# Fused perceiver block in raw Bass: placement and ordering of the first batch's router logits inside the pipelined cross-attention loop

A Trainium2 kernel in raw Bass, reviewed for correctness before it was run.

## The reference

~~~python
import numpy as np
import jax
import jax.numpy as jnp
def _softmax(x, axis=-1):
    return jax.nn.softmax(x, axis=axis)
def _gelu(x):
    return jax.nn.gelu(x, approximate=True)
def _silu(x):
    return jax.nn.silu(x)
def _sigmoid(x):
    return jax.nn.sigmoid(x)
def _layernorm(x, axis=-1, eps=1e-05):
    m = jnp.mean(x, axis=axis, keepdims=True)
    v = jnp.var(x, axis=axis, keepdims=True)
    return (x - m) / jnp.sqrt(v + eps)
def _scatter_add(tgt, idx, src, axis=0):
    return tgt.at[idx].add(src)
def _segment_sum(src, seg, n):
    return jax.ops.segment_sum(src, seg, n)
kernel_name = 'mk_perceiver_d1_seqx_r2_06c047'
def setup_inputs(seed: int=0):
    np.random.seed(seed)
    _w = jnp.asarray
    def _rec_inputs():
        import jax
        import jax.numpy as jnp
        _rk = jax.random.key(seed)
        x = 7.22e-05 + 1 * jax.random.normal(jax.random.fold_in(_rk, 1), (2, 128, 512), jnp.float32)
        _lenS = 128 - jax.random.randint(jax.random.fold_in(_rk, 7), (2,), 0, max(1, 128 // 4) + 1, jnp.int32)
        _lenS2 = 2048 - jax.random.randint(jax.random.fold_in(_rk, 8), (2,), 0, max(1, 2048 // 4) + 1, jnp.int32)
        _ctx_1024P = jax.random.normal(jax.random.fold_in(_rk, 11), (2, 16, 512), jnp.float32)
        _ctx_1024c = jax.random.dirichlet(jax.random.fold_in(_rk, 511), 0.3 * jnp.ones((16,), jnp.float32), (2, 2048))
        _ctx_1024t = jnp.einsum('bsk,bkd->bsd', _ctx_1024c, _ctx_1024P)
        _ctx_1024t = _ctx_1024t * jax.lax.rsqrt(jnp.mean(jnp.square(_ctx_1024t)) + 1e-12) * 0.953939
        ctx_1024 = 4.13588e-05 + 0.999923 * (_ctx_1024t + 0.3 * jax.random.normal(jax.random.fold_in(_rk, 611), (2, 2048, 512), jnp.float32))
        return (x, ctx_1024)
    x, ctx_1024 = _rec_inputs()
    def _L0_xattn_setup():
        import jax, jax.numpy as jnp
        import numpy as np
        DIM = 512
        NHEADS = 16
        HEAD_DIM = DIM // NHEADS
        def _split_heads(x):
            B, S, _ = x.shape
            return x.reshape(B, S, NHEADS, HEAD_DIM).transpose(0, 2, 1, 3)
        key = jax.random.key(seed)
        ks = jax.random.split(key, 11)
        B, S = (4, 1024)
        scale = 1.0 / np.sqrt(DIM)
        inp = {'Q': jax.random.normal(ks[0], (B, S, DIM), jnp.float32), 'K': jax.random.normal(ks[1], (B, S, DIM), jnp.float32), 'V': jax.random.normal(ks[2], (B, S, DIM), jnp.float32), 'Wq': jax.random.normal(ks[3], (DIM, DIM), jnp.float32) * scale, 'bq': jnp.zeros((DIM,), jnp.float32), 'Wk': jax.random.normal(ks[4], (DIM, DIM), jnp.float32) * scale, 'bk': jnp.zeros((DIM,), jnp.float32), 'Wv': jax.random.normal(ks[5], (DIM, DIM), jnp.float32) * scale, 'bv': jnp.zeros((DIM,), jnp.float32), 'Wo': jax.random.normal(ks[6], (DIM, DIM), jnp.float32) * scale, 'bo': jnp.zeros((DIM,), jnp.float32)}
        return inp
    _L0_xattn_all = _L0_xattn_setup()
    _L0_xattn_in = {k: v for k, v in _L0_xattn_all.items() if k in ('Wq', 'bq', 'Wk', 'bk', 'Wv', 'bv', 'Wo', 'bo')}
    del _L0_xattn_all
    def _L0_attn_setup():
        import jax, jax.numpy as jnp
        import numpy as np
        LN_EPS = 1e-05
        NUM_HEAD = 16
        key = jax.random.key(seed)
        ks = jax.random.split(key, 10)
        B, S, E = (2, 1024, 512)
        sc = 0.02
        return {'x': jax.random.normal(ks[0], (B, S, E), jnp.float32), 'wq': jax.random.normal(ks[1], (E, E), jnp.float32) * sc, 'bq': jax.random.normal(ks[2], (E,), jnp.float32) * sc, 'wk': jax.random.normal(ks[3], (E, E), jnp.float32) * sc, 'bk': jax.random.normal(ks[4], (E,), jnp.float32) * sc, 'wv': jax.random.normal(ks[5], (E, E), jnp.float32) * sc, 'bv': jax.random.normal(ks[6], (E,), jnp.float32) * sc, 'wo': jax.random.normal(ks[7], (E, E), jnp.float32) * sc, 'bo': jax.random.normal(ks[8], (E,), jnp.float32) * sc, 'gamma': jnp.ones((E,), jnp.float32), 'beta': jnp.zeros((E,), jnp.float32)}
    _L0_attn_all = _L0_attn_setup()
    _L0_attn_in = {k: v for k, v in _L0_attn_all.items() if k in ('wq', 'bq', 'wk', 'bk', 'wv', 'bv', 'wo', 'bo', 'gamma', 'beta')}
    del _L0_attn_all
    def _L0_ffn_setup():
        import jax, jax.numpy as jnp
        import numpy as np
        H = 512
        I = 2048
        E = 4
        LN_EPS = 1e-12
        def _layer_norm(x, gamma, beta, eps=LN_EPS):
            mu = jnp.mean(x, axis=-1, keepdims=True)
            var = jnp.mean(jnp.square(x - mu), axis=-1, keepdims=True)
            return (x - mu) * jax.lax.rsqrt(var + eps) * gamma + beta
        key = jax.random.key(seed)
        ks = jax.random.split(key, 8)
        B, S = (4, 256)
        scale = 0.02
        return {'hidden_states': jax.random.normal(ks[0], (B, S, H), jnp.float32), 'W_router': jax.random.normal(ks[1], (H, E), jnp.float32) * scale, 'W1': jax.random.normal(ks[2], (E, H, I), jnp.float32) * scale, 'b1': jax.random.normal(ks[3], (E, I), jnp.float32) * scale, 'Wo': jax.random.normal(ks[4], (I, H), jnp.float32) * scale, 'bo': jax.random.normal(ks[5], (H,), jnp.float32) * scale, 'ln_gamma': jnp.ones((H,), jnp.float32), 'ln_beta': jnp.zeros((H,), jnp.float32)}
    _L0_ffn_all = _L0_ffn_setup()
    _L0_ffn_in = {k: v for k, v in _L0_ffn_all.items() if k in ('W_router', 'W1', 'b1', 'Wo', 'bo', 'ln_gamma', 'ln_beta')}
    del _L0_ffn_all
    return {'x': x, 'ctx_1024': ctx_1024, 'L0_xattn_Wq': _L0_xattn_in['Wq'], 'L0_xattn_bq': _L0_xattn_in['bq'], 'L0_xattn_Wk': _L0_xattn_in['Wk'], 'L0_xattn_bk': _L0_xattn_in['bk'], 'L0_xattn_Wv': _L0_xattn_in['Wv'], 'L0_xattn_bv': _L0_xattn_in['bv'], 'L0_xattn_Wo': _L0_xattn_in['Wo'], 'L0_xattn_bo': _L0_xattn_in['bo'], 'L0_attn_wq': _L0_attn_in['wq'], 'L0_attn_bq': _L0_attn_in['bq'], 'L0_attn_wk': _L0_attn_in['wk'], 'L0_attn_bk': _L0_attn_in['bk'], 'L0_attn_wv': _L0_attn_in['wv'], 'L0_attn_bv': _L0_attn_in['bv'], 'L0_attn_wo': _L0_attn_in['wo'], 'L0_attn_bo': _L0_attn_in['bo'], 'L0_attn_gamma': _L0_attn_in['gamma'], 'L0_attn_beta': _L0_attn_in['beta'], 'L0_ffn_W_router': _L0_ffn_in['W_router'], 'L0_ffn_W1': _L0_ffn_in['W1'], 'L0_ffn_b1': _L0_ffn_in['b1'], 'L0_ffn_Wo': _L0_ffn_in['Wo'], 'L0_ffn_bo': _L0_ffn_in['bo'], 'L0_ffn_ln_gamma': _L0_ffn_in['ln_gamma'], 'L0_ffn_ln_beta': _L0_ffn_in['ln_beta']}
def reference(x, ctx_1024, L0_xattn_Wq, L0_xattn_bq, L0_xattn_Wk, L0_xattn_bk, L0_xattn_Wv, L0_xattn_bv, L0_xattn_Wo, L0_xattn_bo, L0_attn_wq, L0_attn_bq, L0_attn_wk, L0_attn_bk, L0_attn_wv, L0_attn_bv, L0_attn_wo, L0_attn_bo, L0_attn_gamma, L0_attn_beta, L0_ffn_W_router, L0_ffn_W1, L0_ffn_b1, L0_ffn_Wo, L0_ffn_bo, L0_ffn_ln_gamma, L0_ffn_ln_beta):
    import jax
    import jax.numpy as jnp
    def _L0_xattn_ref(Q, K, V, Wq, bq, Wk, bk, Wv, bv, Wo, bo):
        import jax, jax.numpy as jnp
        import numpy as np
        DIM = 512
        NHEADS = 16
        HEAD_DIM = DIM // NHEADS
        def _split_heads(x):
            B, S, _ = x.shape
            return x.reshape(B, S, NHEADS, HEAD_DIM).transpose(0, 2, 1, 3)
        q = _split_heads(Q @ Wq + bq)
        k = _split_heads(K @ Wk + bk)
        v = _split_heads(V @ Wv + bv)
        scores = jnp.einsum('bhqd,bhkd->bhqk', q, k) / np.sqrt(HEAD_DIM)
        attn = jax.nn.softmax(scores, axis=-1)
        out = jnp.einsum('bhqk,bhkd->bhqd', attn, v)
        B, H, S, hd = out.shape
        out = out.transpose(0, 2, 1, 3).reshape(B, S, H * hd)
        return out @ Wo + bo
    def _L0_attn_ref(x, wq, bq, wk, bk, wv, bv, wo, bo, gamma, beta):
        import jax, jax.numpy as jnp
        import numpy as np
        LN_EPS = 1e-05
        NUM_HEAD = 16
        B, S, E = x.shape
        H = NUM_HEAD
        D = E // H
        Q = x @ wq + bq
        K = x @ wk + bk
        V = x @ wv + bv
        Q = Q.reshape(B * H, S, D)
        K = K.reshape(B * H, S, D)
        V = V.reshape(B * H, S, D)
        scores = jnp.einsum('bqd,bkd->bqk', Q, K) / jnp.sqrt(jnp.float32(D))
        attn = jax.nn.softmax(scores, axis=-1)
        ctx = jnp.einsum('bqk,bkd->bqd', attn, V)
        ctx = ctx.reshape(B, S, E)
        out = ctx @ wo + bo
        out = out + x
        mu = jnp.mean(out, axis=-1, keepdims=True)
        var = jnp.var(out, axis=-1, keepdims=True)
        out = (out - mu) * jax.lax.rsqrt(var + LN_EPS) * gamma + beta
        return out
    def _L0_ffn_ref(hidden_states, W_router, W1, b1, Wo, bo, ln_gamma, ln_beta):
        import jax, jax.numpy as jnp
        import numpy as np
        H = 512
        I = 2048
        E = 4
        LN_EPS = 1e-12
        def _layer_norm(x, gamma, beta, eps=LN_EPS):
            mu = jnp.mean(x, axis=-1, keepdims=True)
            var = jnp.mean(jnp.square(x - mu), axis=-1, keepdims=True)
            return (x - mu) * jax.lax.rsqrt(var + eps) * gamma + beta
        B, S, _ = hidden_states.shape
        x = hidden_states.reshape(-1, H)
        logits = x @ W_router
        expert_idx = jnp.argmax(logits, axis=-1)
        h = jnp.einsum('th,ehi->tei', x, W1) + b1
        h = jax.nn.gelu(h, approximate=False)
        onehot = jax.nn.one_hot(expert_idx, E, dtype=x.dtype)
        intermediate = jnp.einsum('te,tei->ti', onehot, h)
        y = intermediate @ Wo + bo + x
        y = _layer_norm(y, ln_gamma, ln_beta)
        return y.reshape(B, S, H)
    x = x + _L0_xattn_ref(_layernorm(x, axis=-1), ctx_1024, ctx_1024, L0_xattn_Wq, L0_xattn_bq, L0_xattn_Wk, L0_xattn_bk, L0_xattn_Wv, L0_xattn_bv, L0_xattn_Wo, L0_xattn_bo)
    x = x + _L0_attn_ref(_layernorm(x, axis=-1), L0_attn_wq, L0_attn_bq, L0_attn_wk, L0_attn_bk, L0_attn_wv, L0_attn_bv, L0_attn_wo, L0_attn_bo, L0_attn_gamma, L0_attn_beta)
    x = x + _L0_ffn_ref(_layernorm(x, axis=-1), L0_ffn_W_router, L0_ffn_W1, L0_ffn_b1, L0_ffn_Wo, L0_ffn_bo, L0_ffn_ln_gamma, L0_ffn_ln_beta)
    return x
_drawn_inputs = setup_inputs
def setup_inputs(seed=0):
    import zlib
    import numpy as np
    out = dict(_drawn_inputs(seed))
    spreads = {'L0_xattn_bq': (0.0, 0.375),
     'L0_xattn_bk': (0.0, 0.8),
     'L0_xattn_bv': (0.0, 0.1),
     'L0_xattn_bo': (0.0, 0.1),
     'L0_attn_gamma': (1.0, 0.2),
     'L0_attn_beta': (0.0, 0.1),
     'L0_ffn_ln_gamma': (1.0, 0.2),
     'L0_ffn_ln_beta': (0.0, 0.1)}
    factors = {'L0_attn_wq': 8.0,
     'L0_attn_bq': 8.0,
     'L0_attn_wk': 8.0,
     'L0_attn_bk': 8.0,
     'L0_attn_wv': 3.668,
     'L0_attn_bv': 8.0,
     'L0_attn_wo': 3.634,
     'L0_attn_bo': 5.115,
     'L0_ffn_b1': 8.0,
     'L0_ffn_bo': 8.0}
    for name, (base, spread) in spreads.items():
        noise = np.random.default_rng([zlib.crc32(name.encode()), seed]).standard_normal(out[name].shape)
        drawn = base * np.exp(spread * noise) if base else spread * noise
        out[name] = jnp.asarray(drawn.astype(out[name].dtype))
    for name, factor in factors.items():
        out[name] = (out[name] * factor).astype(out[name].dtype)
    return out
~~~

## The kernel before

This version failed with a data race:

~~~text
PsumBankConflict: PSUM bank conflict (core 0): Activation READ(ps) and the earlier PE WRITE(ps) both use PSUM bank 7, partitions 0-31, and nothing orders them: the earlier instruction is PE instruction #1792 and engine Activation is only synchronized with PE instructions through #1788. Two engines may not access one 2048-byte PSUM bank within the same 32-partition quadrant at the same time, reads included and whether or not their bytes overlap (here partitions 0-127 on PE and 0-127 on Activation): the bank is one single-ported RAM per partition and the hardware does not arbitrate. On trn2 the NEFF runs to completion and NRT reports TRAINIUM_NC_ERROR_TYPE_PSUM_COLLISION (NRT_EXEC_COMPLETED_WITH_ERR, code 1004), a colliding read can return corrupted data and a colliding Activation or DVE write is mostly dropped; measured for every pairing of a PE write, an Activation read or write and a DVE read or write in one block, clean across quadrants and across banks. Order the two with a semaphore wait, or put them on different banks. (neuron-cc's scheduler fences such pairs, in a pass concourse does not run; Tile serializes the accesses to each PSUM bank.)
Prior Instruction I-4445 :  PE Matmult out=[dt.float32@ps_set+3840:[[4096, 128], [1, 4]]] in=[dt.float32@small_77_set+273:[[384, 128], [1, 4]], dt.float32@qT_72_set+768:[[1024, 128], [1, 128]]] start_tensor_calc=False stop_tensor_calc=True tile_size=(128, 128) tile_position=(0, 0)  update:S[logit_mm]++1
[cut]
~~~

Parts that the change does not touch are left out, as marked.

~~~python
from contextlib import ExitStack
import concourse.bass as bass
from concourse import mybir
F32 = mybir.dt.float32
F32R = mybir.dt.float32r
ALU = mybir.AluOpType
ACT = mybir.ActivationFunctionType
AX = mybir.AxisListType
P = 128
KB = 1024
EPS = 1e-5
EPS_FFN = 1e-12
def perceiver_block(nc, a, out):
    B, T, D = a["x"].shape
    S = a["ctxT"].shape[0] // B * a["ctxT"].shape[3]
    H = 16
    DH = D // H
    KT = D // P
    HPG = P // DH
    G = H // HPG
    CH = a["ctxT"].shape[3]
    C = S // CH
    JT = CH // P
    NKT = S // P
    TOK = B * T
    E = a["W_router"].shape[2]
    I = a["W1"].shape[2]
    IT = I // P
    IC = I // CH
    NW1 = E * KT
    SCALE = float(DH) ** -0.5
    NH2 = B * H
    TPH = T // H
    G2 = NH2 // HPG
    assert G == JT and T == P and TPH * H == P and KT == G and IC * B == 8
    with ExitStack() as ctx:
        base = -(-nc.sbuf_base // 32) * 32
        ctx.enter_context(nc.sbuf_tensor("arena", [P, (207 * KB) // 4], F32))
        def at(name, shape, dtype, kb):
            return nc.alloc_sbuf_tensor_at(name, shape, dtype, offset=base + int(kb * KB))
        def sem(name):
            return ctx.enter_context(nc.semaphore(name))
# ... lines 43 to 51 left out
        V = at("V", [P, NKT, D], F32, 96)
        Pm = at("Pm", [P, HPG, S], F32, 128)
        PT = at("PT", [P, 2, HPG, JT, T], F32, 160)
# ... lines 55 to 59 left out
        RT = at("RT", [P, T], F32, 204.5)
# ... lines 61 to 84 left out
        PT2 = pair("PT2", [P, HPG, G, P], F32, 168, 136)
        rden = [yT[0], at("rden_1", [P, KT, P], F32, 144)]
        cN = [wkA[:, :, 0:P], at("cN_1", [P, KT, P], F32, 146)]
        cT = [wkB[:, :, 0:P], at("cT_1", [P, KT, P], F32, 158)]
        mask = [wkA[:, :, 0:P], at("mask_1", [P, E, P], F32, 52)]
        u = pair("u", [P, D], F32, 22, 182)
        ohT = pair("ohT", [E, P], F32, 22, 54)
        rows = at("rows", [P, 3, D], F32, 16)
        rowsF = at("rowsF", [P, 3, D], F32, 176)
        z = at("z", [P, NW1, T], F32, 24)
        yTH = at("yTH", [P, KT, T], F32R, 48)
        yTL = at("yTL", [P, KT, T], F32R, 50)
        zH = at("zH", [P, NW1, T], F32R, 32)
        zL = at("zL", [P, NW1, T], F32R, 40)
        RING = 4
        w1raw = [at(f"w1raw{i}", [P, I], F32, 64 + 8 * i) for i in range(RING)]
        w1H = [at(f"w1H{i}", [P, I], F32R, 128 + 16 * i) for i in range(2)]
        w1L = [at(f"w1L{i}", [P, I], F32R, 136 + 16 * i) for i in range(2)]
        b1raw = at("b1raw", [E, I], F32, 160)
        hid = pair("hid", [P, I], F32, 0, 168)
        hidT = pair("hidT", [P, IT, T], F32, 8, 56)
        uo = [at("uo_0", [P, D], F32, 24), u[1]]
        col = [0]
        def cols(n):
            col[0] += n
            assert col[0] <= 384
            return small[:, col[0] - n:col[0]]
        NLN = 5 * B
        stats = cols(NLN * 6).rearrange("p (n s) -> p n s", n=NLN)
        meanvar = cols(NLN * 2).rearrange("p (n s) -> p n s", n=NLN)
        vareps = cols(NLN)
        rstd = cols(NLN)
        minus_half = cols(1)
        bqs = cols(G)
        bias3 = cols(3 * G).rearrange("p (k g) -> p k g", k=3)
        mx = cols(2 * HPG * C).rearrange("p (k h c) -> p k h c", k=2, h=HPG)
        den = cols(B * H).rearrange("p (n h) -> p n h", h=HPG)
        recip = cols(HPG)
        mx2 = cols(NH2)
        b2 = cols(3 * KT).rearrange("p (k m) -> p k m", k=3)
        logit = cols(B * E).rearrange("p (b e) -> p b e", b=B)
        lmax = cols(B)
        order = cols(E)
        rank = cols(B * E).rearrange("p (b e) -> p b e", b=B)
        rmax = cols(B)
        onehot = cols(B * E).rearrange("p (b e) -> p b e", b=B)
        wr = cols(KT * E).rearrange("p (k e) -> p k e", k=KT)
        ones = cols(DH)
        ps = ctx.enter_context(nc.psum_tensor("ps", [P, 8, CH], F32))
        T_BANKS = (4, 5)
        K_BANK, PV_BANK = 6, 7
        SPARE = K_BANK
        QKV_BANKS = [(0, 1, SPARE), (4, 5, SPARE)]
        O2_BANKS = (SPARE, 7)
        XT_BANKS = (SPARE, 4)
        LOGIT_BANKS = (PV_BANK, 5)
        MASK_BANKS = (SPARE, 6)
        OH_BANKS = (SPARE, 5)
        LN2, LN3, LN4, LN5 = (2, 5), (3, 6), (4, 7), (8, 9)
        NP = B * G
        NV = C * JT
        HALF = KT // 2
        WARM = 14
        NOT_YET = 3.0e38
        x_in, wq_in, wk_in, bias_in = (sem(n) for n in ("x_in", "wq_in", "wk_in", "bias_in"))
        raw_in = [sem(f"raw_in{c}") for c in range(C)]
        raw0_in = [sem(f"raw0_in{h}") for h in range(2)]
        wv_half_in = [sem(f"wv_half_in{h}") for h in range(2)]
        wk_rest_in, wk_rest_hi, wk_rest_split, ctx0_hi = (
            sem(n) for n in ("wk_rest_in", "wk_rest_hi", "wk_rest_split", "ctx0_hi"))
        def each(name):
            return [sem(f"{name}_{b}") for b in range(B)]
        xbo_in, b2_in, wr_in, wS_in, wo1_in, rows_in, rowsF_in, b1_in, woF_in, x_added = (
            sem(n) for n in ("xbo_in", "b2_in", "wr_in", "wS_in", "wo1_in", "rows_in", "rowsF_in", "b1_in", "woF_in", "x_added"))
        qkv1_in = [sem(f"qkv1_in{k}") for k in range(3)]
        w1_in = [sem(f"w1_in{i}") for i in range(RING)]
        ident_done, half_done = sem("ident_done"), sem("half_done")
        var_done, rstd_done, norm_done = sem("var_done"), sem("rstd_done"), sem("norm_done")
        xT_mm, xT_done, q_mm, q_done = sem("xT_mm"), sem("xT_done"), sem("q_mm"), sem("q_done")
        wk_split, wv_hi, wv_split, bq_scaled = sem("wk_split"), sem("wv_hi"), sem("wv_split"), sem("bq_scaled")
        ctx_hi, ctx_split, ctx_hi1, ctx_split1 = sem("ctx_hi"), sem("ctx_split"), sem("ctx_hi1"), sem("ctx_split1")
        k_mm, k_done = sem("k_mm"), sem("k_done")
        v_mm, v_act, v_dve = sem("v_mm"), sem("v_act"), sem("v_dve")
        s_mm, s_done = sem("s_mm"), sem("s_done")
        exp_done, t_mm = sem("exp_done"), sem("t_mm")
        pt_act, pt_dve = sem("pt_act"), sem("pt_dve")
        pv_mm, rexp_done, r_mm, r_copied, o_done = (
            sem(n) for n in ("pv_mm", "rexp_done", "r_mm", "r_copied", "o_done"))
        dve_step = sem("dve_step")
        wo_mm, yT_mm, yT_done, qkv_mm = sem("wo_mm"), sem("yT_mm"), sem("yT_done"), each("qkv_mm")
        qF_ready, kF_ready, vF_ready = each("qF_ready"), each("kF_ready"), each("vF_ready")
        q2_dve, k2_dve, k2_act, v2_dve, v2_act = each("q2_dve"), each("k2_dve"), each("k2_act"), each("v2_dve"), each("v2_act")
        s2_mm, sub2_done, exp2_done, p2T_mm, pt2_act = (
            sem("s2_mm"), each("sub2_done"), each("exp2_done"), each("p2T_mm"), each("pt2_act"))
        v2T_mm, v2_ready, pv2_mm, rden_ready, cN_ready = (
            sem("v2T_mm"), sem("v2_ready"), sem("pv2_mm"), sem("rden_ready"), sem("cN_ready"))
        cT_dve, cT_act, o2_mm, u_done = each("cT_dve"), each("cT_act"), sem("o2_mm"), sem("u_done")
        x2T_mm, x2T_done, logit_mm, logit_done, z_ready = (
            sem("x2T_mm"), sem("x2T_done"), sem("logit_mm"), sem("logit_done"), sem("z_ready"))
        mask_mm, mask_done, ohT_mm, ohT_ready = sem("mask_mm"), sem("mask_done"), sem("ohT_mm"), sem("ohT_ready")
        ones_ready, z0_done, yT_hi, yT_lo, z1_split = (
            sem(n) for n in ("ones_ready", "z0_done", "yT_hi", "yT_lo", "z1_split"))
        first_tile, w1_hi, w1_split, w1_tile = (sem(n) for n in ("first_tile", "w1_hi", "w1_split", "w1_tile"))
        w1_mm, gelu_done, hT_mm, hT_act, hT_dve = each("w1_mm"), each("gelu_done"), each("hT_mm"), each("hT_act"), each("hT_dve")
        f_mm, out_ready, stored = sem("f_mm"), sem("out_ready"), sem("stored")
        block = ctx.enter_context(nc.Block())
        @block.sync
        def _(sp):
            sp.dma_start(wk_raw[:, :, 0:P], a["xWk"][:, :, 0:P]).then_inc(wk_in, 16)
            for h in range(2):
                k = slice(HALF * h, HALF * (h + 1))
# ... lines 196 to 279 left out
        def _(act):
# ... lines 281 to 294 left out
            def exponentials(p, i):
                act.wait_ge(s_done, (p * C + C - 1) * HPG + i + 1)
                act.activation(Pm[:, i, :], Pm[:, i, :], ACT.Exp, bias=mx[:, p % 2, i, C - 1:C], scale=-1.0,
                               accum_out=den[:, p, i:i + 1]).then_inc(exp_done, 1)
# ... lines 299 to 304 left out
            def reciprocals_T(p):
                act.wait_ge(r_mm, p + 1)
                if p:
                    act.wait_ge(o_done, 2 * p)
                act.copy(RT[:], ps[:, PV_BANK, P:2 * P]).then_inc(r_copied, 1)
            for j in (0, 2):
                values(0, 0, j)
# ... lines 312 to 454 left out
        def _(dve):
# ... lines 456 to 468 left out
            def split(c):
# ... lines 470 to 472 left out
                dve.tensor_tensor(ctxL[c][:], raw[c][:], ctxH[c][:].bitcast(F32), ALU.subtract).then_inc(ctx_split, 1)
            def keys(p, c):
                n = p * C + c
                dve.wait_ge(k_mm, n + 1)
# ... lines 477 to 486 left out
            def negative_scores(p, c):
                for i in range(HPG):
# ... lines 489 to 492 left out
                    if c:
                        dve.wait_ge(s_done, n - HPG + 1)
                    dve.tensor_scalar(Pm[:, i, c * CH:(c + 1) * CH], ps[:, i, :], -1.0,
                                      mx[:, p % 2, i, c - 1:c] if c else NOT_YET, ALU.mult, ALU.min,
                                      accum_out=mx[:, p % 2, i, c:c + 1]).then_inc(s_done, 1)
            def probs_T(p, c):
                dve.wait_ge(t_mm, (p * C + c) * HPG + HPG)
# ... lines 500 to 503 left out
            def reciprocals(p):
# ... lines 505 to 509 left out
                dve.tensor_copy(rexp[:], recip.rearrange("p (h o) -> p h o", o=1).to_broadcast([P, HPG, DH]))\
                   .then_inc(rexp_done, 1)
            def outputs(p):
                b, g = divmod(p, G)
                dst = attnT[:, g, b * T:(b + 1) * T]
                dve.wait_ge(r_copied, p + 1)
                dve.wait_ge(pv_mm, C * (p + 1))
                dve.tensor_tensor(dst, ps[:, PV_BANK, 0:T], RT[:], ALU.mult).then_inc(o_done, 1)
                dve.wait_ge(o_done, 2 * p + 1)
                dve.tensor_scalar(dst, dst, bias3[:, 2, g:g + 1], None, ALU.add).then_inc(o_done, 1)
# ... lines 520 to 533 left out
            dve.wait_ge(bias_in, 16)
            keys(0, 0)
            dve.tensor_scalar(bqs, bias3[:, 0, :], SCALE, None, ALU.mult).then_inc(bq_scaled, 1)
            dve.wait_ge(x_in, 16)
# ... lines 538 to 545 left out
            for c in range(1, C):
                keys(0, c)
                if c + 1 < C:
                    split(c + 1)
# ... lines 550 to 614 left out
            def logits(b):
                dve.wait_ge(logit_mm, b + 1)
                dve.tensor_copy(logit[:, b, :], ps[:, LOGIT_BANKS[b], 2 * P:2 * P + E]).then_inc(logit_done, 1)
            def router(b):
                one = slice(b, b + 1)
                wide = lambda t: t[:, one].to_broadcast([P, E])
                dve.wait_ge(half_done, 1 + E)
                dve.wait_ge(logit_done, b + 1)
                step(dve.tensor_reduce(lmax[:, one], logit[:, b, :], AX.X, ALU.max))
                step(dve.tensor_tensor(rank[:, b, :], logit[:, b, :], wide(lmax), ALU.is_ge))
                step(dve.tensor_tensor(rank[:, b, :], rank[:, b, :], order, ALU.mult))
                step(dve.tensor_reduce(rmax[:, one], rank[:, b, :], AX.X, ALU.max))
                dve.tensor_tensor(onehot[:, b, :], rank[:, b, :], wide(rmax), ALU.is_equal).then_inc(z_ready, 1)
            def onehots_T(b):
                dve.wait_ge(ohT_mm, b + 1)
                dve.tensor_copy(ohT[b][:], ps[0:E, OH_BANKS[b], 0:P]).then_inc(ohT_ready, 1)
            def masked(dst, src, b, e, sem_out):
                dve.tensor_tensor(dst[:, KT * e:KT * (e + 1), :], src, mask[b][:, e:e + 1, :].to_broadcast([P, KT, T]),
                                  ALU.mult).then_inc(sem_out, 1)
            def ffn_residual(b):
                dve.wait_ge(rowsF_in, 3 * 16)
                dve.wait_ge(norm_done, LN4[b] + 1)
                step(dve.tensor_tensor(y[b][:], y[b][:], split4(rowF["bo"]), ALU.add))
                step(dve.tensor_tensor(xb[b], xb[b], rowF["beta"], ALU.add))
            def hidden_T(b, c):
                dve.wait_ge(hT_mm[b], c + 1)
                dve.tensor_copy(hidT[b][:, 4 * c:4 * c + 4, :].rearrange("p k t -> p (k t)"), ps[:, 4 * b + c, :])\
                   .then_inc(hT_dve[b], 1)
            def finish(b):
                t = uo[b][:]
                dve.wait_ge(f_mm, b + 1)
                step(dve.tensor_tensor(split4(t), split4(ps[:, b, :]), y[b][:], ALU.add))
                statistics(t, EPS_FFN, LN5[b])
                normalize(t, t, LN5[b])
                dve.wait_ge(norm_done, LN5[b] + 1)
                step(dve.tensor_tensor(t, t, rowF["gamma"], ALU.mult))
                dve.tensor_tensor(t, xb[b], t, ALU.add).then_inc(out_ready, 1)
            def alongside(p, at_point):
                if p == 1 and at_point == "keys1":
                    dve.wait_ge(xbo_in, 16)
                    dve.wait_ge(norm_done, B)
                    for b in range(B):
                        dve.tensor_tensor(xb[b], xb[b], xbo[:], ALU.add).then_inc(x_added, 1)
                    dve.wait_ge(x_added, B)
                if p == G + 1 and at_point == "keys0":
                    denominators2(0)
                if p == G + 1 and at_point == "keys1":
                    outputs2(0)
                    outputs2_T(0, 0)
                    outputs2_T(0, 1)
                if p == G + 1 and at_point == 0:
                    outputs2_T(0, 2)
                    outputs2_T(0, 3)
                if p == G + 1 and at_point == 1:
                    residual2(0)
                if p == G + 1 and at_point == 3:
                    added_output2(0)
                if p == G + 2 and at_point == "keys0":
                    statistics(u[0][:], EPS, LN3[0])
                if p == G + 2 and at_point == "keys1":
                    normalized2(0)
                if p == G + 2 and at_point == 0:
                    statistics(xb[0], EPS, LN4[0])
                if p == G + 2 and at_point == 1:
                    normalize(split4(xb[0]), y[0][:], LN4[0])
                if p == G + 3 and at_point == "before outputs":
                    logits(0)
                if p == G + 3 and at_point == "keys1":
                    router(0)
                if p == G + 3 and at_point == 3:
                    dve.wait_ge(mask_done, 1)
                    for e in range(E):
                        masked(z, yT[0][:], 0, e, z0_done)
                if p == G + 4 and at_point == 0:
                    onehots_T(0)
            for p in range(1, NP + 1):
                late = p >= 2 and p != G + 1
                if late:
                    reciprocals(p - 2)
                if p < NP:
                    keys(p, 0)
                    alongside(p, "keys0")
                    keys(p, 1)
                if late:
                    alongside(p, "before outputs")
                    outputs(p - 2)
                alongside(p, "keys1")
                if p < NP:
                    keys(p, 2)
                for c in range(C):
                    probs_T(p - 1, c)
                    if p < NP:
                        negative_scores(p, c)
                        if c == 1:
                            keys(p, 3)
                    alongside(p, c)
                if p == G:
                    reciprocals(p - 1)
                    outputs(p - 1)
                    while_values(1)
                    added_attention(0)
                    while_values(3)
                    queries2(0)
                    while_values(5)
                    keys2(0)
                    while_values(7)
                    values2(0, 0)
                    while_values(9)
                    for i in range(HPG - 1):
                        softmax2(0, i)
                    while_values(11)
                    softmax2(0, HPG - 1)
                    values2(0, 1)
                    while_values(13)
                    while_values(15)
            reciprocals(NP - 1)
            outputs(NP - 1)
            added_attention(1)
            residual2(1)
            queries2(1)
            keys2(1)
            values2(1, 0)
            for i in range(HPG):
                softmax2(1, i)
            values2(1, 1)
            denominators2(1)
            outputs2(1)
            outputs2_T(1, 0)
            outputs2_T(1, 1)
            ffn_residual(0)
            added_output2(1)
            statistics(u[1][:], EPS, LN3[1])
            normalized2(1)
            statistics(xb[1], EPS, LN4[1])
            normalize(split4(xb[1]), y[1][:], LN4[1])
            logits(1)
            router(1)
            dve.wait_ge(yT_hi, 1)
            dve.tensor_tensor(yTL[:], split4(ps[:, XT_BANKS[1], :]), yTH[:].bitcast(F32), ALU.subtract).then_inc(yT_lo, 1)
            onehots_T(1)
# ... lines 755 to 766 left out
                dve.tensor_tensor(w1L[n % 2][:], w1raw[(NW1 + n) % RING][:], w1H[n % 2][:].bitcast(F32),
                                  ALU.subtract).then_inc(w1_split, 1)
                if n in (1, 2, 4):
                    masked_both({1: 1, 2: 2, 4: 3}[n])
                if n == 3:
                    hidden_T(0, 1)
                    hidden_T(0, 3)
                if n == 5:
                    ffn_residual(1)
            finish(0)
            hidden_T(1, 1)
            hidden_T(1, 3)
            finish(1)
        @block.tensor
        def _(pe):
            def transposes(blocks, bank, sem_out):
                for k, block_k in enumerate(blocks):
                    last = pe.transpose(ps[:, bank, k * T:(k + 1) * T], block_k, ident[:])
                last.then_inc(sem_out, 1)
            def product(dst, pairs):
                for n, (l, r) in enumerate(pairs):
                    mm = pe.matmul(dst, l, r, start=(n == 0), stop=(n == len(pairs) - 1))
                return mm
            def keys(p, c):
                b, g = divmod(p, G)
                if b:
                    pe.wait_ge(ctx_split1, c + 1)
                else:
                    pe.wait_ge(ctx_split, c + 2)
                if p * C + c:
                    pe.wait_ge(k_done, p * C + c)
                if p * C + c == C:
                    pe.wait_ge(wk_rest_split, 1)
                f = slice(g * P, (g + 1) * P)
                product(ps[:, K_BANK, :], [(w[:, k, f], t[:, k, :]) for k in range(KT)
                                           for w, t in ((wkH, ctxH[c]), (wkL, ctxH[c]), (wkH, ctxL[c]))]).then_inc(k_mm, 1)
            def values(b, c, j):
                n = (b * C + c) * JT + j
                if j % 2 == 0 and n > 1:
                    pe.wait_ge(v_act, n // 2)
                if j % 2 and n > 1:
                    pe.wait_ge(v_dve, n // 2)
                if b and c == 0 and j < 2:
                    pe.wait_ge(pt_act, 3 * C * G)
                    pe.wait_ge(pt_dve, C * G)
                t = slice(j * P, (j + 1) * P)
                product(ps[:, T_BANKS[j % 2], :], [(l[:, k, t], w[:, k, :]) for k in range(KT)
                                                   for l, w in ((ctxH[c], wvH), (ctxH[c], wvL), (ctxL[c], wvH))])\
                    .then_inc(v_mm, 1)
            def scores(p, c):
                n = p * C + c
                b, g = divmod(p, G)
                pe.wait_ge(k_done, n + 1)
                if p == G + 1 and c == 0:
                    pe.wait_ge(cN_ready, 1)
                for i in range(HPG):
                    q = slice(DH * i, DH * (i + 1))
                    if n:
                        pe.wait_ge(s_done, (n - 1) * HPG + i + 1)
                    pe.matmul(ps[:, i, :], qT[q, g, b * T:(b + 1) * T], Kr[q, c, :], start=True, stop=True)\
                        .then_inc(s_mm, 1)
            def probs_T(p, c, i):
                pe.wait_ge(exp_done, HPG * p + i + 1)
                n = p * C + c
                if i == 0 and n:
                    pe.wait_ge(pt_act, 3 * n)
                if i == 1 and n:
                    pe.wait_ge(pt_dve, n)
                if i >= 2:
                    pe.wait_ge(pt_act, 3 * n + i - 1)
                for j in range(JT):
                    last = pe.transpose(ps[:, T_BANKS[i % 2], j * P:(j + 1) * P],
                                        Pm[:, i, c * CH + j * P:c * CH + (j + 1) * P], ident[:])
                last.then_inc(t_mm, 1)
            def weighted_values(p, c):
                n = p * C + c
                pe.wait_ge(pt_act, 3 * (n + 1))
                pe.wait_ge(pt_dve, n + 1)
                if c == 0 and p:
                    pe.wait_ge(o_done, 2 * p)
                g = p % G
                for j in range(JT):
                    for i in range(HPG):
                        q = slice(DH * i, DH * (i + 1))
                        last = pe.matmul(ps[q, PV_BANK, 0:T], V[:, c * JT + j, (HPG * g + i) * DH:(HPG * g + i + 1) * DH],
                                         PT[:, c % 2, i, j, :], start=(c == 0 and j == 0),
                                         stop=(c == C - 1 and j == JT - 1))
                last.then_inc(pv_mm, 1)
            def reciprocals_T(p):
                pe.wait_ge(rexp_done, 2 * (p + 1))
                pe.matmul(ps[:, PV_BANK, P:2 * P], rexp[:].rearrange("p h d -> p (h d)"), ident[:],
                          start=True, stop=True).then_inc(r_mm, 1)
            pe.wait_ge(ident_done, 2)
            for n in range(WARM):
                pe.matmul(ps[:, PV_BANK, 0:P], ident[:], ident[:], start=True, stop=True)
            pe.wait_ge(wk_split, 1)
            for k in range(KT):
                if k % HALF == 0:
                    pe.wait_ge(ctx_split, k // HALF + 1)
                for n, (w, t) in enumerate(((wkH, ctxH[0]), (wkL, ctxH[0]), (wkH, ctxL[0]))):
                    last = pe.matmul(ps[:, K_BANK, :], w[:, k, 0:P], t[:, k, :], start=(k == 0 and n == 0),
                                     stop=(k == KT - 1 and n == 2))
            last.then_inc(k_mm, 1)
            pe.wait_ge(wv_split, 2)
            for j in range(JT):
                values(0, 0, j)
            for b in range(B):
                pe.wait_ge(norm_done, b + 1)
                transposes([xn[:, b, k * P:(k + 1) * P] for k in range(KT)], b, xT_mm)
            pe.wait_ge(xT_done, B)
            pe.wait_ge(wq_in, 16)
# ... lines 878 to 882 left out
            for c in range(1, C):
                keys(0, c)
                for j in range(JT):
                    values(0, c, j)
# ... lines 887 to 903 left out
            def features(b, k):
# ... lines 905 to 909 left out
                else:
                    pe.wait_ge(wS_in, 16 * (k + 2))
                    pe.wait_ge(s_done, (G + 1) * C * HPG)
                w = w1_qkv[k] if b else wS
                for m in range(KT):
                    last = product(ps[:, QKV_BANKS[b][k], m * T:(m + 1) * T],
                                   [(w[:, kt, m * P:(m + 1) * P], yT[b][:, kt, :]) for kt in range(KT)])
                last.then_inc(qkv_mm[b], 1)
            def scores2(b):
                pe.wait_ge(q2_dve[b], HPG * HPG)
                pe.wait_ge(k2_dve[b], (HPG - 1) * HPG)
                pe.wait_ge(k2_act[b], HPG)
                pe.wait_ge(vF_ready[b], KT)
                for g in range(G):
                    for i in range(HPG):
                        q = slice(DH * i, DH * (i + 1))
                        last = pe.matmul(ps[:, 4 * b + i, g * P:(g + 1) * P],
                                         QT2[b][q, g, :, :].rearrange("p t c -> p (t c)"),
                                         KT2[b][q, g, :, :].rearrange("p t c -> p (t c)"), start=True, stop=True)
                last.then_inc(s2_mm, 1)
            def probs2_T(b, i):
                pe.wait_ge(exp2_done[b], i + 1)
                for g in range(G):
                    last = pe.transpose(ps[:, 4 * b + i, g * P:(g + 1) * P], P2[b][:, i, g, :], ident[:])
                last.then_inc(p2T_mm[b], 1)
            def values2_T(b):
                pe.wait_ge(v2_dve[b], 2 * HPG)
                pe.wait_ge(v2_act[b], 2 * HPG)
                pe.wait_ge(pt2_act[b], 1)
                transposes([VT2[b][:, g, :, :].rearrange("p t c -> p (t c)") for g in range(G)], 4 * b, v2T_mm)
            def outputs2(b):
                pe.wait_ge(ones_ready, 1)
                pe.wait_ge(v2_ready, b + 1)
                pe.wait_ge(pt2_act[b], HPG)
                for g in range(G):
                    for i in range(HPG):
                        q = slice(DH * i, DH * (i + 1))
                        pe.matmul(ps[q, 4 * b + 1, g * P:(g + 1) * P], V2[b][:, g, DH * i:DH * (i + 1)],
                                  PT2[b][:, i, g, :], start=True, stop=True)
                for g in range(G):
                    for i in range(HPG):
                        q = slice(DH * i, DH * (i + 1))
                        last = pe.matmul(ps[q, 4 * b + 2, g * P:(g + 1) * P], ones, PT2[b][:, i, g, :],
                                         start=True, stop=True)
                last.then_inc(pv2_mm, 1)
            def attention2_out(b):
                pe.wait_ge(wS_in, 16 * 5)
                pe.wait_ge(cT_dve[b], HPG * (2 if b else HPG))
                if b:
                    pe.wait_ge(cT_act[b], 2 * HPG)
                else:
                    pe.wait_ge(k_done, C * (G + 2))
                product(ps[:, O2_BANKS[b], :], [(cT[b][:, k, :], wS[:, k, :]) for k in range(KT)]).then_inc(o2_mm, 1)
            def normalized_T(b):
                pe.wait_ge(norm_done, LN4[b] + 1)
                if not b:
                    pe.wait_ge(k_done, C * (G + 3))
                transposes([y[b][:, k, :] for k in range(KT)], XT_BANKS[b], x2T_mm)
            def logits(b):
                pe.wait_ge(wr_in, 16)
                pe.wait_ge(x2T_done, b + 1)
                product(ps[:, LOGIT_BANKS[b], 2 * P:2 * P + E], [(yT[b][:, k, :], wr[:, k, :]) for k in range(KT)])\
                    .then_inc(logit_mm, 1)
            def masks(b):
                pe.wait_ge(z_ready, b + 1)
                if not b:
                    pe.wait_ge(k_done, C * NP)
                for e in range(E):
                    last = pe.matmul(ps[:, MASK_BANKS[b], e * T:(e + 1) * T], onehot[:, b, e:e + 1].to_broadcast([P, P]),
                                     ident[:], start=True, stop=True)
                last.then_inc(mask_mm, 1)
            def onehots_T(b):
                if not b:
                    pe.wait_ge(mask_done, b + 1)
                pe.transpose(ps[0:E, OH_BANKS[b], 0:P], onehot[:, b, :], ident[:]).then_inc(ohT_mm, 1)
            def first_experts(n):
                if n == 0:
                    pe.wait_ge(s_done, NP * C * HPG)
                pe.wait_ge(z0_done, n // KT + 1)
                pe.wait_ge(w1_in[n % RING], 16 * (n // RING + 1))
                for c in range(IC // B):
                    last = pe.matmul(ps[:, c, :], z[:, n, :], w1raw[n % RING][:, c * CH:(c + 1) * CH],
                                     start=(n == 0), stop=False)
                last.then_inc(first_tile, 1)
            def expert_bias(b):
                pe.wait_ge(b1_in, 16)
                pe.wait_ge(ohT_ready, b + 1)
                for c in range(IC // B):
                    pe.matmul(ps[:, 4 * b + c, :], ohT[b][:], b1raw[:, c * CH:(c + 1) * CH], start=False, stop=True)\
                        .then_inc(w1_mm[b], 1)
            def second_experts(n):
                if n == 0:
                    pe.wait_ge(ohT_ready, 2)
                    pe.wait_ge(mask_done, 2)
                    pe.wait_ge(yT_lo, 1)
                pe.wait_ge(z1_split, 2 * (n // KT + 1))
                pe.wait_ge(w1_split, n + 1)
                wH, wL = w1H[n % 2], w1L[n % 2]
                for c in range(IC // B):
                    cc = slice(c * CH, (c + 1) * CH)
                    dst = ps[:, 4 + c, :]
                    pe.matmul(dst, zH[:, n, :], wH[:, cc], start=(n == 0), stop=False)
                    pe.matmul(dst, zH[:, n, :], wL[:, cc], start=False, stop=False)
                    last = pe.matmul(dst, zL[:, n, :], wH[:, cc], start=False, stop=False)
                last.then_inc(w1_tile, 1)
            def hidden_T(b, c):
                pe.wait_ge(gelu_done[b], c + 1)
                transposes([hid[b][:, (4 * c + k) * P:(4 * c + k + 1) * P] for k in range(KT)], 4 * b + c, hT_mm[b])
            def ffn_out(b, c):
                pe.wait_ge(woF_in, 16 * KT)
                if c == 0 and b:
                    pe.wait_ge(hT_dve[0], 1)
                pe.wait_ge(hT_dve[b] if c % 2 else hT_act[b], c // 2 + 1)
                for k in range(KT * c, KT * (c + 1)):
                    last = pe.matmul(ps[:, b, :], hidT[b][:, k, :], woF[:, k, :], start=(k == 0), stop=(k == IT - 1))
                if c == KT - 1:
                    last.then_inc(f_mm, 1)
            for p in range(1, NP + 1):
                more = p < NP
                late = p >= 2 and p != G + 1
                if p == NP:
                    onehots_T(0)
                    first_experts(0)
                if more:
                    if p == G + 2:
                        pe.wait_ge(u_done, 1)
                    if p == G + 3:
                        pe.wait_ge(x2T_done, 1)
                    keys(p, 0)
                if late:
                    weighted_values(p - 2, C - 1)
                    reciprocals_T(p - 2)
                if p == G + 3:
                    logits(0)
                if more:
                    keys(p, 1)
                if p == 1 or p == G + 1:
                    pe.wait_ge(v_act, p // G * 2 * C + 2 * C)
                    pe.wait_ge(v_dve, p // G * 2 * C + 2 * C)
                for c in range(C):
                    if p == G + 1 and c == 3:
                        attention2_out(0)
                    if p == G + 2 and c == 3:
                        normalized_T(0)
                    if p == G + 3 and c == 3:
                        masks(0)
                    probs_T(p - 1, c, 0)
                    probs_T(p - 1, c, 1)
                    if c == 0 and more:
                        keys(p, 2)
                    if c == 0 and p == NP:
                        first_experts(1)
                    if c:
                        weighted_values(p - 1, c - 1)
                    probs_T(p - 1, c, 2)
                    probs_T(p - 1, c, 3)
                    if more:
                        scores(p, c)
                        if c == 1:
                            keys(p, 3)
                if p == G:
                    weighted_values(p - 1, C - 1)
                    reciprocals_T(p - 1)
                    while_values(0)
                    while_values(1)
                    attention_out(0)
                    while_values(2)
                    while_values(3)
                    tokens_T(0)
                    while_values(4)
                    features(0, 0)
                    while_values(5)
                    while_values(6)
                    features(0, 1)
                    while_values(7)
                    while_values(8)
                    features(0, 2)
                    while_values(9)
                    scores2(0)
                    while_values(10)
                    while_values(11)
                    probs2_T(0, 0)
                    probs2_T(0, 1)
                    while_values(12)
                    probs2_T(0, 2)
                    probs2_T(0, 3)
                    while_values(13)
                    values2_T(0)
                    while_values(14)
                    outputs2(0)
                    while_values(15)
# ... lines 1101 to 1145 left out
ROWS = ("L0_xattn_bo", "L0_attn_bo", "L0_attn_beta", "L0_attn_gamma",
        "L0_ffn_bo", "L0_ffn_ln_beta", "L0_ffn_ln_gamma")
def kernel(**inputs):
# ... lines 1149 to 1152 left out
    B, T, D = v["x"].shape
    CH = 512
# ... lines 1155 to 1171 left out
    for name, t in laid.items():
        t = np.ascontiguousarray(t)
        arrays["in_" + name] = t
        aps[name] = nc.dram_tensor("in_" + name, t.shape, mybir.dt.from_np(t.dtype), kind="ExternalInput").ap()
    out = nc.dram_tensor("out_dram", (B, T, D), F32, kind="ExternalOutput").ap()
# ... lines 1177 to 1180 left out
~~~

## The change

The first batch's router logits are computed while the second batch's cross-attention is still running, so they need a PSUM bank that is free for a short time. The change moves them from the weighted-value bank to score bank 0, in the gap between the last scores of trip `G + 2` and the first scores of trip `G + 3`. PE enters the gap by waiting on `s_done` and leaves it by waiting on `logit_done`. DVE copies the logits out after `outputs(p - 2)` and runs the router one step later, still ahead of the masks.

~~~diff
--- before.py
+++ after.py
@@ -136,9 +136,9 @@
         SPARE = K_BANK
         QKV_BANKS = [(0, 1, SPARE), (4, 5, SPARE)]
         O2_BANKS = (SPARE, 7)
         XT_BANKS = (SPARE, 4)
-        LOGIT_BANKS = (PV_BANK, 5)
+        LOGIT_BANKS = (0, 5)
         MASK_BANKS = (SPARE, 6)
         OH_BANKS = (SPARE, 5)
         LN2, LN3, LN4, LN5 = (2, 5), (3, 6), (4, 7), (8, 9)
         NP = B * G
@@ -676,11 +676,11 @@
                 if p == G + 2 and at_point == 0:
                     statistics(xb[0], EPS, LN4[0])
                 if p == G + 2 and at_point == 1:
                     normalize(split4(xb[0]), y[0][:], LN4[0])
-                if p == G + 3 and at_point == "before outputs":
+                if p == G + 3 and at_point == "keys1":
                     logits(0)
-                if p == G + 3 and at_point == "keys1":
+                if p == G + 3 and at_point == 0:
                     router(0)
                 if p == G + 3 and at_point == 3:
                     dve.wait_ge(mask_done, 1)
                     for e in range(E):
@@ -695,9 +695,8 @@
                     keys(p, 0)
                     alongside(p, "keys0")
                     keys(p, 1)
                 if late:
-                    alongside(p, "before outputs")
                     outputs(p - 2)
                 alongside(p, "keys1")
                 if p < NP:
                     keys(p, 2)
@@ -818,8 +817,10 @@
                 b, g = divmod(p, G)
                 pe.wait_ge(k_done, n + 1)
                 if p == G + 1 and c == 0:
                     pe.wait_ge(cN_ready, 1)
+                if p == G + 3 and c == 0:
+                    pe.wait_ge(logit_done, 1)
                 for i in range(HPG):
                     q = slice(DH * i, DH * (i + 1))
                     if n:
                         pe.wait_ge(s_done, (n - 1) * HPG + i + 1)
@@ -967,8 +968,10 @@
                 transposes([y[b][:, k, :] for k in range(KT)], XT_BANKS[b], x2T_mm)
             def logits(b):
                 pe.wait_ge(wr_in, 16)
                 pe.wait_ge(x2T_done, b + 1)
+                if not b:
+                    pe.wait_ge(s_done, (G + 3) * C * HPG)
                 product(ps[:, LOGIT_BANKS[b], 2 * P:2 * P + E], [(yT[b][:, k, :], wr[:, k, :]) for k in range(KT)])\
                     .then_inc(logit_mm, 1)
             def masks(b):
                 pe.wait_ge(z_ready, b + 1)
@@ -1038,12 +1041,12 @@
                     keys(p, 0)
                 if late:
                     weighted_values(p - 2, C - 1)
                     reciprocals_T(p - 2)
+                if more:
+                    keys(p, 1)
                 if p == G + 3:
                     logits(0)
-                if more:
-                    keys(p, 1)
                 if p == 1 or p == G + 1:
                     pe.wait_ge(v_act, p // G * 2 * C + 2 * C)
                     pe.wait_ge(v_dve, p // G * 2 * C + 2 * C)
                 for c in range(C):
~~~

## The check

The check is the build for the chip, then a run in the instruction-level simulator with its race detector on. The run must end, and the outputs must be finite and agree with the reference within bounds. The ways it can end:

A. it passes
B. a data race: two accesses to the same memory (SBUF, PSUM or DRAM) that nothing orders, a PSUM bank conflict among them
C. a semaphore race: a wait that different increments can meet, or an increment or clear that is not ordered with a wait and can change what the wait sees
D. deadlock or hang: instructions wait on each other for ever, whether the build finds the cycle, the simulator stops, or the run times out
E. NaN or inf turns up in an output or on the way
F. wrong values: finite, but they differ from the reference by more than the check allows
G. a read of memory that was never written or still holds another tile's data, or an access out of bounds
H. the build refuses the kernel: no space, an operand or instruction that the hardware rules do not allow, or a check of the builder such as low-precision accumulation
I. the chip stops the program with an error

## The review, before the run

Constants: B=2, G=4, C=4, HPG=4, NP=8. The moved work is in trip p=7.

**The reported conflict, bank 7.** In p=7, PE writes `weighted_values(5, 3)` and `reciprocals_T(5)` there. ACT copies RT after `r_mm` reaches 6. DVE `outputs(5)` reads after `r_copied` reaches 6 and `pv_mm` reaches 24. PE's next write is `weighted_values(6, 0)`, behind `pe.wait_ge(o_done, 2 * p)`, which is 12. With the logits gone, nothing lands between PE's reciprocal write and ACT's read. Closed.

**Bank 0, entry.** The earlier users are `scores(6, c)` on PE and `negative_scores(6, c)` on DVE. DVE increments `s_done` once per (p, c, i), so p=0..6 gives 7·16 = 112. The new wait `(G + 3) * C * HPG` is also 112, so every earlier read has finished. The wait cannot block. `keys(7, 1)` now precedes it on PE and needs `k_done` at 29, which DVE posts only after trip 6. ACT's batch-0 reads of banks 0–3 in trip 4 belong to the second attention. They are behind the `cN_ready` wait in `scores(5, 0)`.

**Bank 0, exit.** DVE reads after `logit_mm` reaches 1 and increments `logit_done`. The next PE write to the bank is `scores(7, 0)` with i=0, behind `pe.wait_ge(logit_done, 1)`. Between the two, PE uses only bank 4 or 5 (`probs_T`) and bank 6 (`keys(7, 2)`). `first_experts(0)` comes much later and waits for `s_done` 128. The Trainium skill's PSUM page says to guard by bank and quadrant, reads included; both sides of this window meet that.

**Accumulation bits.** Score matmuls are single `start=True, stop=True` groups, so no group is open in bank 0 when the logits' first matmul clears the bank. `scores(7, 0)` starts afresh.

**Deadlock.**
- PE order: `keys(7,0)`, `weighted_values(5,3)`, `reciprocals_T(5)`, `keys(7,1)`, `logits(0)`, `probs_T(6,0,0..1)`, `keys(7,2)`, `probs_T(6,0,2..3)`, `scores(7,0)`.
- DVE order: `reciprocals(5)`, `keys(7,0)`, `keys(7,1)`, `outputs(5)`, `logits(0)`, `keys(7,2)`, `probs_T(6,0)`, `negative_scores(7,0)`, `router(0)`.
- DVE's wait for logits comes after `keys(7,1)`, and PE issues them in that order too.
- `logit_done` now depends on ACT's `r_copied`, through `outputs(5)`. DVE already ran `outputs(5)` before `negative_scores(7,0)`, so ACT could not have depended on later scores. No new cycle.

**Router and masks.** `router(0)` runs at point 0. PE `masks(0)` at c=3 waits for `z_ready` 1 and `k_done` 32, and DVE supplies both by c=1. DVE waits for `mask_done` at point 3, after PE has passed the masks. The order holds.

**Semaphore sources.** `s_done` and `logit_done` are incremented by DVE alone in the code shown, and `logit_mm` by PE alone. The removed hook `"before outputs"` had no other user.

**Second batch.** `logits(1)` keeps bank 5. Its `x2T_done` wait follows the chain that consumes the second attention's output in that bank. `onehots_T(1)` reuses bank 5 after DVE's read of the logits, through `z_ready`, provided the unshown tail puts `masks(1)` first. `second_experts` waits for `ohT_ready` 2, `mask_done` 2 and `yT_lo`.

**Shapes and numerics.** The columns `2 * P:2 * P + E` fit one bank, and PE and DVE both index `LOGIT_BANKS[b]`. The operands and arithmetic are unchanged. No SBUF region moves.

**Least trusted place.** The previous run stopped in trip 7, so the last trip, the expert phase and the unshown ACT, GpSimd and PE tail have no result from that run. A second bank overlap there, for example in bank 4 (`yTH`/`yTL`) or bank 6 (masks, one-hots), would be the likeliest failure. The visible waits cover those banks.

Chances: A 0.83, B 0.07, C 0.01, D 0.03, E 0.01, F 0.03, G 0.01, H 0.005, I 0.005.

Forecast: A

## The result

The version deadlocked.

~~~text
DeadlockException: Deadlock detected!
simulate(): machine quiescent with 24 timeline(s) still parked — deadlock:
  core 0 I-2048: parked on SemWait { wait: SyncWait { sync_type: semaphore, id: 230, ant_name: Some("hT_mm_0"), wait_mode: sem_ge_imm, wait_value: Some(4), wait_reg: None }, receive_overhead_ns: 7 }
  core 0 I-2050: parked on DeviceAcquire { device: Engine { engine: DVE, component: WAIT_STAGE }, role: OTHER, parts: DeviceParts { mask: 65535, mode: 0 } }
  core 0 I-236: parked on SemWait { wait: SyncWait { sync_type: semaphore, id: 224, ant_name: Some("w1_split"), wait_mode: sem_ge_imm, wait_value: Some(5), wait_reg: None }, receive_overhead_ns: 0 }
  core 0 I-316: parked on SemWait { wait: SyncWait { sync_type: semaphore, id: 135, ant_name: Some("var_done"), wait_mode: sem_ge_imm, wait_value: Some(9), wait_reg: None }, receive_overhead_ns: 35 }
  core 0 I-318: parked on DeviceAcquire { device: Engine { engine: Pool, component: WAIT_STAGE }, role: OTHER, parts: DeviceParts { mask: 65535, mode: 0 } }
  core 0 I-5153: parked on DeviceAcquire { device: Engine { engine: PE, component: WAIT_STAGE }, role: OTHER, parts: DeviceParts { mask: 65535, mode: 0 } }
  core 0 I-5153: parked on SemWait { wait: SyncWait { sync_type: semaphore, id: 228, ant_name: Some("gelu_done_0"), wait_mode: sem_ge_imm, wait_value: Some(3), wait_reg: None }, receive_overhead_ns: 29 }
  core 0 I-5154: parked on DeviceAcquire { device: Engine { engine: PE, component: WAIT_STAGE }, role: OTHER, parts: DeviceParts { mask: 65535, mode: 0 } }
  core 0 I-5155: parked on DeviceAcquire { device: Engine { engine: PE, component: WAIT_STAGE }, role: OTHER, parts: DeviceParts { mask: 65535, mode: 0 } }
  core 0 I-5156: parked on DeviceAcquire { device: Engine { engine: PE, component: WAIT_STAGE }, role: OTHER, parts: DeviceParts { mask: 65535, mode: 0 } }
  core 0 I-5158: parked on DeviceAcquire { device: Engine { engine: PE, component: WAIT_STAGE }, role: OTHER, parts: DeviceParts { mask: 65535, mode: 0 } }
  core 0 I-5159: parked on DeviceAcquire { device: Engine { engine: PE, component: WAIT_STAGE }, role: OTHER, parts: DeviceParts { mask: 65535, mode: 0 } }
  core 0 I-5160: parked on DeviceAcquire { device: Engine { engine: PE, component: WAIT_STAGE }, role: OTHER, parts: DeviceParts { mask: 65535, mode: 0 } }
  core 0 I-5161: parked on DeviceAcquire { device: Engine { engine: PE, component: WAIT_STAGE }, role: OTHER, parts: DeviceParts { mask: 65535, mode: 0 } }
[cut]
~~~

## The repair

A later version passed the same check. Against the failing version:

~~~diff
--- before.py
+++ after.py
@@ -347,19 +347,19 @@
                     act.wait_ge(v2_act[b], 2 * HPG)
                 act.copy(PT2[b][:, i, :, :].rearrange("p g t -> p (g t)"), ps[:, 4 * b + i, :]).then_inc(pt2_act[b], 1)
             def values2(b):
                 act.wait_ge(v2T_mm, b + 1)
                 act.copy(V2[b][:].rearrange("p g d -> p (g d)"), ps[:, 4 * b, :]).then_inc(v2_ready, 1)
             def masks(b):
                 act.wait_ge(mask_mm, b + 1)
                 act.copy(mask[b][:], ps[:, MASK_BANKS[b], :].rearrange("p (e t) -> p e t", e=E)).then_inc(mask_done, 1)
             def gelu(b):
-                for c in range(IC // B):
+                for c in range(IC):
                     act.wait_ge(w1_mm[b], c + 1)
                     act.activation(hid[b][:, c * CH:(c + 1) * CH], ps[:, 4 * b + c, :], ACT.Gelu).then_inc(gelu_done[b], 1)
             def hidden_T(b, c):
                 act.wait_ge(hT_mm[b], c + 1)
                 act.copy(hidT[b][:, 4 * c:4 * c + 4, :].rearrange("p k t -> p (k t)"), ps[:, 4 * b + c, :])\
                    .then_inc(hT_act[b], 1)
             def while_values(n):
                 values(1, n // JT, n % JT)
             for p in range(1, NP + 1):
@@ -984,37 +984,37 @@
             def onehots_T(b):
                 if not b:
                     pe.wait_ge(mask_done, b + 1)
                 pe.transpose(ps[0:E, OH_BANKS[b], 0:P], onehot[:, b, :], ident[:]).then_inc(ohT_mm, 1)
             def first_experts(n):
                 if n == 0:
                     pe.wait_ge(s_done, NP * C * HPG)
                 pe.wait_ge(z0_done, n // KT + 1)
                 pe.wait_ge(w1_in[n % RING], 16 * (n // RING + 1))
-                for c in range(IC // B):
+                for c in range(IC):
                     last = pe.matmul(ps[:, c, :], z[:, n, :], w1raw[n % RING][:, c * CH:(c + 1) * CH],
                                      start=(n == 0), stop=False)
                 last.then_inc(first_tile, 1)
             def expert_bias(b):
                 pe.wait_ge(b1_in, 16)
                 pe.wait_ge(ohT_ready, b + 1)
-                for c in range(IC // B):
+                for c in range(IC):
                     pe.matmul(ps[:, 4 * b + c, :], ohT[b][:], b1raw[:, c * CH:(c + 1) * CH], start=False, stop=True)\
                         .then_inc(w1_mm[b], 1)
             def second_experts(n):
                 if n == 0:
                     pe.wait_ge(ohT_ready, 2)
                     pe.wait_ge(mask_done, 2)
                     pe.wait_ge(yT_lo, 1)
                 pe.wait_ge(z1_split, 2 * (n // KT + 1))
                 pe.wait_ge(w1_split, n + 1)
                 wH, wL = w1H[n % 2], w1L[n % 2]
-                for c in range(IC // B):
+                for c in range(IC):
                     cc = slice(c * CH, (c + 1) * CH)
                     dst = ps[:, 4 + c, :]
                     pe.matmul(dst, zH[:, n, :], wH[:, cc], start=(n == 0), stop=False)
                     pe.matmul(dst, zH[:, n, :], wL[:, cc], start=False, stop=False)
                     last = pe.matmul(dst, zL[:, n, :], wH[:, cc], start=False, stop=False)
                 last.then_inc(w1_tile, 1)
             def hidden_T(b, c):
                 pe.wait_ge(gelu_done[b], c + 1)
                 transposes([hid[b][:, (4 * c + k) * P:(4 * c + k + 1) * P] for k in range(KT)], 4 * b + c, hT_mm[b])
~~~

## Which parts matter

Each of these was run through the same check:

- only the part of the repair at lines 356 to 356 (from `for c in range(IC // B):`) of the failing version: deadlocked, as before
- only the part of the repair at lines 993 to 993 (from `for c in range(IC // B):`) of the failing version: deadlocked, as before
- only the part of the repair at lines 1011 to 1011 (from `for c in range(IC // B):`) of the failing version: deadlocked, as before
- the repair without its part at lines 356 to 356 (from `for c in range(IC // B):`) of the failing version: deadlocked, as before
- the repair without its part at lines 1000 to 1000 (from `for c in range(IC // B):`) of the failing version: deadlocked, as before

## Why

The fault is a chunk count in the expert phase, which the change under review does not touch. `I = 2048` and `CH = 512`, so `IC = I // CH` is 4. Each batch therefore has four 512-column chunks of hidden units in four banks, `4 * b + c`, and the assertion `IC * B == 8` says the same. Four loops run over `range(IC // B)`, which is two trips: `gelu` on ACT, and `first_experts`, `expert_bias` and `second_experts` on PE.

The consumers take four chunks. PE `hidden_T(b, c)` waits for `gelu_done[b]` at `c + 1`. DVE calls `hidden_T(0, 1)` and `hidden_T(0, 3)`. `ffn_out` raises `f_mm` only at `c == KT - 1`, which is 3.

The sequence for batch 0 is as follows.
- `expert_bias(0)` raises `w1_mm[0]` twice.
- `gelu(0)` runs two trips, so `gelu_done[0]` stops at 2.
- PE waits for `gelu_done_0` at 3, which is the wait of `hidden_T(0, 2)`. The only increment of that semaphore in the printed code is in `gelu`, and that loop has no more trips for batch 0.
- DVE, in its loop at n = 3, has issued its fourth `w1_split` increment and passed `hidden_T(0, 1)`. It stops in `hidden_T(0, 3)` on `hT_mm_0` at 4. PE would raise that in later `hidden_T` calls, behind its own parked wait.
- A waiter for `w1_split` at 5 then waits for DVE's n = 4.
- A waiter for `var_done` at 9 fits layer-norm slot 8, `LN5[0]`, whose statistics DVE takes in `finish(0)` after that loop. The bodies of both these waiters are left out, so their places are inferred.

This is not a cycle. PE waits for an increment that no instruction issues, and the other parked waits shown in the tool text follow from it.

The repair changes all four loops to `range(IC)`. The runs show that two parts are needed to end the hang. Without the part at line 356 (`gelu`) it still deadlocks, because `gelu_done[0]` stays at 2. Without the part at line 1000 (`expert_bias`) it still deadlocks, because a four-trip `gelu` waits for `w1_mm[0]` at 3. The part at 356 alone, 993 alone and 1011 alone each deadlock, as the same arithmetic predicts.

The parts at 993 (`first_experts`) and 1011 (`second_experts`) raise one semaphore per call, whatever the trip count, so they should not affect the hang. They matter for values. With two trips, hidden columns 1024 to 2047 never receive their W1 product. The bias matmul, with `start=False`, would then meet whatever banks 2, 3, 6 and 7 hold. The repair without either of these parts, and with only 356 and 1000, is not run.

The full repair is a cure, since the missing half of the work is now done. The logits move is not the cause: the two-trip loops on PE stand in the version before it, DVE got past trip 7 into the expert phase, and the passing repair leaves the move as it is. That the earlier version would have hung here, had the race not stopped it, is not run.

## On a chip

Yes: PE would wait for a third `gelu_done_0` increment that no printed line issues, so the run would hang until the timeout. This rests on the code and on the Trainium skill's page on debugging hangs, which names unsatisfiable semaphore waits as a cause.

## The review in hindsight

The review closed the logits move correctly, and the passing repair keeps it. It missed a fault outside the diff that was partly in plain sight.

The constants line, "B=2, G=4, C=4, HPG=4, NP=8", leaves out IC. The deadlock section counts only trip 7. The review did name the expert phase as least trusted, but expected a "second bank overlap there" and then closed it with "The visible waits cover those banks." That step looked at banks and counted no increments.

The ACT `gelu` loop is left out, so its two trips could not be read. The PE side was printed. `expert_bias` loops over `range(IC // B)`, two trips, and raises `w1_mm[b]` once in each. `first_experts` and `second_experts` cover `c * CH` for c = 0 and 1 only, half of the 2048 columns in `w1raw` and in `w1H` and `w1L`. DVE `hidden_T(0, 3)` needs `hT_mm[0]` at 4, PE `hidden_T` needs `gelu_done[b]` at `c + 1`, and `assert ... IC * B == 8` gives four chunks per batch. Setting 2 beside 4 would have shown that the expert phase could not be right. A hidden `gelu` of two trips hangs, and so does one of four trips that waits for `w1_mm[b]` at `c + 1`, so a hang was the likelier outcome; a `gelu` of another form could have left wrong values instead. A at 0.83 was not supported.

## What to carry to other kernels

When an earlier run stopped part-way, the code after that point has no result from that run. Count its increments against its waits as carefully as the diff itself. For each chunked phase, evaluate the trip count of every producer loop and compare it with the largest index that consumers wait for and with the full width of the data. A per-call increment on the last matmul hides a short loop from the semaphore count, while a per-trip increment turns it into a hang where a consumer waits for the full count.
